# A change to a kernel

A Trainium2 kernel in raw Bass. Each change is traced through the code before it is run; then its result is given, and at the end why.

## The inputs

From the reference program:

~~~python
kernel_name = 'mk_perceiver_d2_seqx_r4_f7acd6'
~~~

The reference program's inputs, by name, type and shape:

~~~text
x: float32 [2, 256, 256]
ctx_1024: float32 [2, 4096, 256]
L0_xattn_Wq: float32 [256, 256]
L0_xattn_bq: float32 [256]
L0_xattn_Wk: float32 [256, 256]
L0_xattn_bk: float32 [256]
L0_attn_Wq: float32 [256, 256]
L0_attn_bq: float32 [256]
L0_attn_Wk: float32 [256, 256]
L0_attn_bk: float32 [256]
L0_attn_Wv: float32 [256, 256]
L0_attn_bv: float32 [256]
L0_attn_Wo: float32 [256, 256]
L0_attn_bo: float32 [256]
L0_attn_beta: float32 [1]
L0_ffn_cn_w1: float32 [256, 256]
L0_ffn_cn_b1: float32 [256]
L0_ffn_cn_w2: float32 [256, 128]
L0_ffn_cn_b2: float32 [128]
L0_ffn_cn_w3: float32 [128, 64]
L0_ffn_cn_b3: float32 [64]
L0_ffn_cn_w4: float32 [64, 1]
L0_ffn_cn_b4: float32 [1]
L0_ffn_gc_w1: float32 [256, 128]
L0_ffn_gc_b1: float32 [128]
L0_ffn_gc_w2: float32 [128, 64]
L0_ffn_gc_b2: float32 [64]
L0_ffn_gc_w3: float32 [64, 1]
L0_ffn_gc_b3: float32 [1]
L0_ffn_adaptive_range: float32 [1]
L1_xattn_Wq: float32 [256, 256]
L1_xattn_bq: float32 [256]
L1_xattn_Wk: float32 [256, 256]
L1_xattn_bk: float32 [256]
L1_xattn_Wv: float32 [256, 256]
L1_xattn_bv: float32 [256]
L1_attn_Q: float32 [16, 64, 256]
L1_attn_K: float32 [16, 64, 256]
L1_attn_VO: float32 [16, 256, 256]
L1_ffn_in_proj_w: float32 [768, 256]
L1_ffn_in_proj_b: float32 [768]
L1_ffn_out_proj_w: float32 [256, 256]
L1_ffn_out_proj_b: float32 [256]
L1_ffn_ln1_g: float32 [256]
L1_ffn_ln1_b: float32 [256]
L1_ffn_ln2_g: float32 [256]
L1_ffn_ln2_b: float32 [256]
L1_ffn_wg: float32 [256, 8]
L1_ffn_w1: float32 [8, 256, 1024]
L1_ffn_b1: float32 [8, 1024]
L1_ffn_w2: float32 [8, 1024, 256]
L1_ffn_b2: float32 [8, 256]
~~~

## The kernel

This version passes the check below. Parts that the changes do not touch are left out, as marked.

~~~python
from contextlib import ExitStack
from itertools import chain
import math
import numpy as np
import concourse.bass as bass
from concourse import mybir
ALU = mybir.AluOpType
ACT = mybir.ActivationFunctionType
AX = mybir.AxisListType
F32 = mybir.dt.float32
F16 = mybir.dt.float16
U32 = mybir.dt.uint32
P = 128
B, SEQ, D = 2, 256, 256
N = B * SEQ
NT = N // P
DC = D // P
# ... lines 18 to 20 left out
KT = CH // P
NG = B * NCH
NU = NT
# ... lines 24 to 35 left out
E6, FF, CAP = 8, 1024, 64
# ... lines 37 to 40 left out
COL = {n: i for i, n in enumerate(COLS)}
NORMS = [("x", 0), ("x", 1), ("a", 0), ("f", 0), ("a", 1), ("y", 0), ("f", 1), ("y", 1), ("l", 0), ("l", 1), ("m", 0),
         ("m", 1), ("m", 2)]
NORM = {n: i for i, n in enumerate(NORMS)}
# ... lines 45 to 77 left out
PE, ACTE, DVE = range(3)
# ... lines 79 to 96 left out
            (4, 8, 11, 13, 14, 15, 17, 18, 23, 24, 25, 26, 30, 30, 32, 33, 34, 35, 40, 45, 46, 50, 51, 53, 54, 56, 57,
             58,),
            (3, 3, 5, 13, 14, 15, 16, 18, 23, 23, 23, 24, 24, 28, 30, 33, 34, 40, 45, 49, 52, 53, 53, 55, 59, 59, 61,
             62,),
            (3, 4, 8, 10, 10, 12, 16, 18, 20, 21, 23, 24, 26, 27, 28, 30, 31, 34, 43, 45, 47, 49, 51, 53, 55, 56, 58,
             59,),
        ),
        (
            (76, 93, 94, 94, 97, 105, 109, 109, 109, 119, 120,),
            (80, 88, 89, 94, 100, 106, 114, 114, 114, 118, 118,),
            (70, 83, 91, 99, 103, 112, 113, 114, 116, 122, 123,),
        ),
    ),
)
BETWEEN = (
    "aayyayaaaayyyayaaayayyayya",
    "aaaayayayyaayyayayyayaaa",
    "yaaaayyayaayayyayayaayaaa",
)
def acc_bank(u):
    return 6 if u % 2 == 0 else 1
def side_banks(what, b=0):
    return (4, 5, 6) if (what, b) == ("a", 1) else (4, 5, 7) if what == "x" or (what, b) == ("l", 1) else (2, 3, 7)
def side_steps(engine, L, half, steps):
# ... lines 121 to 126 stand in the diff
        if fill and k in FILL_BETWEEN:
            fill(FILL_BETWEEN[k])
        next(side0 if which == "y" else attention1, None)
    for _ in chain(side0, attention1):
        pass
def ahead(order, i, n):
    j = i + n
    return order[j][1:] if 0 <= j < len(order) and order[j][0] == "A" else None
def finishes(order, i, n):
    j = i - n
    return order[j][1] if 0 <= j < len(order) and order[j][0] == "A" and order[j][2] == NCH - 1 else None
def build(nc, x, ctx, consts, cols, w_x, w_a, w_ao, b_a, w_f1, w_f2, w_f3, w_f4, w_g1, w_g2, w_g3, w_y, w_yv, b_yv,
          w_l, w_vo, w_in, w_out, rows6, w_gate, w_e1, b_e1, w_e2, b_e2, consts6, out):
    with ExitStack() as stack:
        def sb(name, shape, dt=F32):
            return stack.enter_context(nc.sbuf_tensor(name, shape, dt))
        sems = {}
        def s(name):
            if name not in sems:
                sems[name] = stack.enter_context(nc.semaphore(name))
            return sems[name]
        ps = stack.enter_context(nc.psum_tensor("ps", [P, 8, 512], F32))
        def bank(i, **dims):
            return ps[:, i, :] if not dims else ps[:, i, :].rearrange("p (a b) -> p a b", **dims)
        ctx_nat = sb("ctx_nat", [P, B * KV // P * D])
        ctx_tr = sb("ctx_tr", [P, DC * B * KV])
# ... lines 153 to 155 left out
        X = sb("X", [P, NT, D])
        pth = sb("pth", [P, 2, CH], F16)
        ptl = sb("ptl", [P, 2, CH], F16)
        qtl = sb("qtl", [P, 2, DC, N], F16)
# ... lines 160 to 173 left out
        CN = ctx_nat[:, :].bitcast(F16).rearrange("p (t h d) -> p t h d", h=2, d=D)
        CT = ctx_tr[:, :].bitcast(F16).rearrange("p (t h c k) -> p t h c k", h=2, c=DC, k=P)
        S = arena[:, 0:SRING * CH].rearrange("p (n k) -> p n k", n=SRING)
        pt3 = arena[:, SRING * CH:(SRING + 1) * CH].bitcast(F16).rearrange("p (h k) -> p h k", h=2)
# ... lines 178 to 183 left out
        ident16 = work[:, 3584:3648].bitcast(F16)
# ... lines 185 to 199 left out
        h1, h2, h3 = [in_chunks(a) for a in fA], fB, [a[0:64, 0:SEQ] for a in fA]
# ... lines 201 to 217 left out
        wl = ctx_nat[:, 4096:8192].bitcast(F16).rearrange("p (j h n) -> p j h n", j=H5 // 2, h=2)
        QK5 = ctx_tr[:, 0:8192].bitcast(F16).rearrange("p (h j i n) -> p h j i n", h=2, j=H5 // 2, i=2)
        xl5 = [a.bitcast(F16).rearrange("p (h t d) -> p h t d", h=2, t=2) for a in (wts[:, 0:512], ctx_tr[:, 10240:10752])]
        xT5 = work[:, 2560:3584].bitcast(F16).rearrange("p (h c n) -> p h c n", h=2, c=DC)
        P5 = ctx_tr[:, 8192:9216].rearrange("p (r t u) -> p r t u", r=2, t=2)
        oT5 = ctx_tr[:, 9216:10240].bitcast(F16).rearrange("p (r h c n) -> p r h c n", r=2, h=2, c=DC)
        vo = arena[:, :].bitcast(F16).rearrange("p (n h c d) -> p n h c d", n=H5, h=2, c=DC)
        vo_stage = work[:, 0:2048].rearrange("p (h c n) -> p h c n", h=4, c=DC)
        neg5 = work[:, 2048:2560].bitcast(F16).rearrange("p (r t u) -> p r t u", r=2, t=2)
        nb5, l5 = small[:, 40:44].rearrange("p (r t) -> p r t", r=2), small[:, 44:48].rearrange("p (r t) -> p r t", r=2)
        tail, rest = ctx_tr[:, 12288:16384], arena[:, 4096:8192]
        w1 = ctx_nat[:, :].rearrange("p (e c f) -> p e c f", e=E6, c=DC)
        w2 = [ctx_tr[:, 2048 * e:2048 * e + 2048] if e < 6 else arena[:, 2048 * (e - 6):2048 * (e - 5)] for e in range(E6)]
        w2 = [w.rearrange("p (f n) -> p f n", f=FC) for w in w2]
        w6i = work[:, 0:1536].rearrange("p (c n) -> p c n", c=DC)
        w6o = work[:, 1536:2048].rearrange("p (c n) -> p c n", c=DC)
        r6 = wts[:, 0:2048]
        b6i, b6o, ln1g, ln1b, ln2g, ln2b = (r6[:, a:z] for a, z in ((0, 768), (768, 1024), (1024, 1280), (1280, 1536),
                                                                    (1536, 1792), (1792, 2048)))
        b2r = wts[:, 2816:3840].rearrange("p (g n) -> p g n", g=E6 // 2)
        wgt = wts[:, 3840:3856].rearrange("p (c n) -> p c n", c=DC)
        b1c = wts[:, 3856:3920].rearrange("p (e f) -> p e f", e=E6)
        x0 = tail[:, 0:1024].rearrange("p (t d) -> p t d", t=NT)
        x0T = tail[:, 1024:2048].rearrange("p (c n) -> p c n", c=DC)
        o6 = tail[:, 2048:3072].rearrange("p (t d) -> p t d", t=NT)
        oT6 = tail[:, 3072:4096].rearrange("p (c n) -> p c n", c=DC)
        qkv = ctx_nat[:, 12288:15360].rearrange("p (t n) -> p t n", t=NT)
        prods = [ctx_nat[:, 15360:16384], rest[:, 2048:3072]]
        Sm = rest[:, 0:1024].bitcast(F16).rearrange("p (t n) -> p t n", t=NT)
        ST = rest[:, 1024:2048].bitcast(F16).rearrange("p (g n) -> p g n", g=E6 // 2)
        y1 = tail[:, 3072:4096].bitcast(F16).rearrange("p (h t d) -> p h t d", h=2, t=NT)
        disT = tail[:, 2048:3072].rearrange("p (c n) -> p c n", c=DC)
        yy = tail[:, 3072:4096].bitcast(F16).rearrange("p (g h n) -> p g h n", g=E6 // 2, h=2)
# ... lines 251 to 256 stand in the diff
        m_ = work[:, 2560:3072]
        bst4 = m_[:, 0:24].rearrange("p (t k) -> p t k", t=NT)
        mv4 = m_[:, 24:32].rearrange("p (t k) -> p t k", t=NT)
        rstd4, m8, gate, slot, mw, head, over = (m_[:, 32 + 4 * i:36 + 4 * i] for i in range(7))
        sc = m_[:, 64:96].rearrange("p (j l m h) -> p j l m h", j=2, l=2, m=2)
        smx = m_[:, 96:112].rearrange("p (j l h) -> p j l h", j=2, l=2)
        lg, e8, t8, u8 = (m_[:, 128 + 32 * i:160 + 32 * i].rearrange("p (t e) -> p t e", t=NT) for i in range(4))
        oh = m_[:, 256:272].bitcast(F16).rearrange("p (t e) -> p t e", t=NT)
        ones16, tris16 = (m_[:, 288 + 64 * i:352 + 64 * i].bitcast(F16) for i in range(2))
        x_tiles = x.rearrange("(t p) d -> p t d", p=P)
        ctx_tiles = ctx.rearrange("(g t p) d -> g p t d", p=P, t=KT)
        out_tiles = out.rearrange("(t p) d -> p t d", p=P)
        def in_step(i, p):
            k = i - H5
            return (i // 2, p) if k < 0 else (k % 8 // 2 * 2 + p, k // 8)
        def queries_times_keys(engine, j):
            q = qkv[:, j:NT:2, 0:256].unsqueeze(2).broadcast_to([P, 2, 2, D])
            k = qkv[:, j:NT:2, 256:512].unsqueeze(1).broadcast_to([P, 2, 2, D])
            return engine.tensor_tensor(prods[j].rearrange("p (l m d) -> p l m d", l=2, m=2), q, k, ALU.mult)
        block = stack.enter_context(nc.Block())
        @block.sync
        def _(sp):
            sp.dma_start(X[:, 0:2, :], x_tiles[:, 0:2]).then_inc(s("x_in0"), 16)
            sp.dma_start(const[:, :, :], consts).then_inc(s("const_in"), 16)
            sp.dma_start(col[:, :], cols).then_inc(s("const_in"), 16)
# ... lines 282 to 294 left out
                    if TURN_AT[t - PE_TURNS] == g:
                        sp.wait_ge(s("ctx_hi"), t + 1)
                        sp.wait_ge(s("ctx_lo"), t + 1)
                        turn_ctx(t)
                if g == 1:
                    sp.dma_start(X[:, 2:4, :], x_tiles[:, 2:4]).then_inc(s("x_in1"), 16)
                if g == LOADS_AT[0]:
                    sp.dma_start(wa, w_a).then_inc(s("wa_in"), 16)
                    sp.dma_start(wao, w_ao).then_inc(s("wa_in"), 16)
                    sp.dma_start(ba, b_a.partition_broadcast(P)).then_inc(s("wa_in"), 16)
                if g == LOADS_AT[1]:
                    for dst, src in ((wf1, w_f1), (wf2, w_f2), (wf3, w_f3), (wg1, w_g1),
                                     (wg2, w_g2), (w41[:, 0:1], w_f4), (w41[:, 1:2], w_g3)):
                        sp.dma_start(dst, src).then_inc(s("wf_in"), 16)
            for g in range(NG - 2, NG):
                sp.wait_ge(s("ctx_hi"), g + 1)
                sp.wait_ge(s("ctx_lo"), g + 1)
                turn_ctx(g)
            sp.wait_ge(s("px_qt"), B)
            sp.dma_start(wx, w_y).then_inc(s("wx_in"), 16)
            sp.wait_ge(s("px_qt"), B + 1)
            sp.dma_start(wyv, w_yv).then_inc(s("wyv_in"), 16)
            sp.dma_start(byv, b_yv.partition_broadcast(P)).then_inc(s("wyv_in"), 16)
            sp.wait_ge(s("av"), NJ + 2 * NCH)
# ... lines 319 to 325 stand in the diff
                    sp.wait_ge(s("vo_hi"), 2 * q - 2)
                    sp.wait_ge(s("vo_lo"), 2 * q - 2)
                sp.dma_start(vo_stage[:, 2 * (q % 2):2 * (q % 2) + 2], w_vo[2 * q:2 * q + 2].rearrange("h (c p) n -> p h c n", p=P))\
                    .then_inc(s("x_in%d" % (q % 2)), 16)
            sp.wait_ge(s("qt_lo"), 2 * B)
            load_vo(0)
            load_vo(1)
            sp.wait_ge(s("av"), 2 * NJ)
            for e in range(4, 6):
                load_w1(e)
            for q in range(2, H5 // 2):
                load_vo(q)
            sp.wait_ge(s("vo_hi"), H5)
            sp.wait_ge(s("vo_lo"), H5)
            for dst, src in ((w6i, w_in), (w6o, w_out), (wgt, w_gate), (b1c, b_e1)):
                sp.dma_start(dst, src).then_inc(s("w6_in"), 16)
            for e in range(E6):
                sp.dma_start(b2r[64 * (e % 2):64 * (e % 2) + 64, e // 2, :], b_e2[e].partition_broadcast(64)).then_inc(s("w6_in"), 16)
            sp.wait_ge(s("l_proj"), H5)
            sp.dma_start(work[:, 3072:3600], consts6).then_inc(s("w6_in"), 16)
            for e in range(4):
                load_w1(e)
            sp.wait_ge(s("l_pv"), H5)
            sp.dma_start(r6, rows6.partition_broadcast(P)).then_inc(s("w6_in"), 16)
# ... lines 350 to 359 left out
            load_w1(6)
            load_w1(7)
            for b in range(B):
                sp.wait_ge(s("x_final"), b + 1)
                sp.dma_start(out_tiles[:, 2 * b:2 * b + 2], X[:, 2 * b:2 * b + 2, :]).then_inc(s("stored"), 16)
            sp.wait_ge(s("stored"), 16 * B)
        @block.tensor
        def _(pe):
            def keep_busy(n, to):
                o = ones[:, :].bitcast(F16)
                for _ in range(n):
                    pe.matmul(ps[:, to, 0:SEQ], o[:, 0:P], o, start=True, stop=True, skip_group_check=True)
# ... lines 372 to 381 left out
            def project(what, b):
                k = (what == "y") * B + b
# ... lines 384 to 391 left out
                for e in range(DC):
                    for c in range(DC):
                        mm = pe.matmul(ps[:, b1, e * SEQ:(e + 1) * SEQ], wx[:, 0, c, e * P:(e + 1) * P], xnT[:, c, :],
# ... lines 395 to 403 left out
                for c in range(DC):
                    for e in range(DC):
                        mm = pe.matmul(ps[:, b2, c * SEQ:(c + 1) * SEQ], wx[:, 1, e, c * P:(c + 1) * P], qT[:, e, :],
# ... lines 407 to 409 left out
            def linear_attention(b):
# ... lines 411 to 429 left out
                for t in range(2):
                    pe.wait_ge(s("a_F"), 2 * b + t + 1)
                    for i, (o, f) in enumerate(((ps[:, b0, :], lambda r: F2[:, r, 0:512]), (ps[:, b1, :], lambda r: F2[:, r, 512:1024]),
# ... lines 433 to 453 left out
            def feed_forward(b):
# ... lines 455 to 461 left out
                for i in range(CYCLES):
# ... lines 463 to 465 left out
                    for m in range(2):
                        for c in range(DC):
                            mm = pe.matmul(ps[:, 7, 0:SEQ] if m and i else ps[:, 2, m * SEQ:(m + 1) * SEQ],
# ... lines 469 to 476 left out
                    for c in range(2):
                        pe.wait_ge(s("f_h1"), 2 * n + c + 1)
                        mm = pe.matmul(ps[:, 3, 0:SEQ], wf2[:, c, :], h1[b][:, c, :], start=(c == 0), stop=(c == 1))
# ... lines 480 to 485 left out
                    pe.matmul(ps[0:64, 3, SEQ:2 * SEQ], wf3, h2[b], start=True, stop=True).then_inc(s("f_3"), 1)
# ... lines 487 to 494 left out
                    pe.matmul(ps[:, 7, SEQ:2 * SEQ], wf4, h3[b], start=True, stop=True).then_inc(s("f_4"), 1)
# ... lines 496 to 503 left out
            def prep(g):
# ... lines 505 to 509 left out
                for h in range(2):
                    to = ps[:, 2 + h, :].bitcast(F16).rearrange("p (t c k) -> p t c k", t=KT, c=DC)
                    for t in range(KT):
                        for c in range(DC):
                            mm = pe.transpose(to[:, t, c, :], CN[:, g * KT + t, h, c * P:(c + 1) * P],
                                              ident16[:, :])
                mm.then_inc(s("ctT_ps"), 1)
            def scores(L, u, c, midway):
                n, b = L * NJ + u * NCH + c, u // 2
                if c == 0 and u % 2 == 0:
                    pe.wait_ge(s("qt_lo"), B * L + b + 1)
                    pe.wait_ge(s("qt_hi"), B * L + b + 1)
# ... lines 522 to 533 left out
                for i, (qh, kh) in enumerate(((0, 0), (0, 1), (1, 0))):
# ... lines 535 to 540 left out
            def turn(L, u, c):
# ... lines 542 to 546 left out
                else:
                    pe.wait_ge(s("qt_lo"), B)
# ... lines 549 to 551 left out
            def values(L, u, c, midway):
# ... lines 553 to 559 left out
                for i in range(KT):
# ... lines 561 to 563 left out
                    pe.matmul(ps[:, acc, :], PH[j % PRING][:, i * P:(i + 1) * P], CN[:, t].rearrange("p h d -> p (h d)"),
                              start=(c == 0 and i == 0), stop=False, skip_group_check=True)
                    mm = pe.matmul(ps[:, acc, 0:D], PL[j % PRING][:, i * P:(i + 1) * P], CN[:, t, 0, :],
                                   start=False, stop=(c == NCH - 1 and i == KT - 1), skip_group_check=True)
# ... lines 568 to 581 left out
            def project5(n):
# ... lines 583 to 588 left out
                for i in range(2):
                    for c in range(DC):
                        for k, (wh, xh) in enumerate(((0, 0), (0, 1), (1, 0))):
                            mm = pe.matmul(ps[:, projection_bank(n), i * SEQ:(i + 1) * SEQ],
                                           wl[:, j, wh, (2 * c + i) * P:(2 * c + i + 1) * P],
                                           xT5[:, xh, c, b * SEQ:(b + 1) * SEQ], start=(c == 0 and k == 0),
                                           stop=(c == DC - 1 and k == 2))
                mm.then_inc(s("l_proj"), 1)
            def attend(L, side_of):
                order = ORDER
                for i, (kind, u, c) in enumerate(order):
# ... lines 600 to 623 left out
            def low_rank_attention():
# ... lines 625 to 628 left out
                def scores5(i):
# ... lines 630 to 634 left out
                    for p in range(2):
                        j, t = in_step(i, p)
                        for n, (qh, kh) in enumerate(((0, 0), (0, 1), (1, 0))):
                            for e in range(2):
                                r = slice(64 * e, 64 * e + 64)
                                mm = pe.matmul(ps[:, e, p * SEQ:(p + 1) * SEQ],
                                               QK5[r, qh, j, 0, b * SEQ + t * P:b * SEQ + (t + 1) * P],
                                               QK5[r, kh, j, 1, b * SEQ:(b + 1) * SEQ], start=(n == 0), stop=(n == 2))
# ... lines 643 to 653 left out
                def mix5(i):
# ... lines 655 to 659 left out
                    for d in range(DC):
                        n = 0
                        for u in range(2):
                            pu = slice(u * SEQ, (u + 1) * SEQ)
                            for xh, pt in ((0, pth), (1, pth), (0, ptl)):
                                mm = pe.matmul(ps[:, 4 + i % 2, d * SEQ:(d + 1) * SEQ], xl5[b][:, xh, u, d * P:(d + 1) * P],
# ... lines 666 to 668 left out
                def out5(i):
# ... lines 670 to 674 left out
                    for p in range(2):
                        j, t = in_step(i, p)
                        h = 2 * j + i % 2
                        for c in range(DC):
                            for n, (oh, vh) in enumerate(((0, 0), (0, 1), (1, 0))):
                                mm = pe.matmul(ps[:, 6 + b, t * D:(t + 1) * D], oT5[:, i % 2, oh, c, p * P:(p + 1) * P],
                                               vo[:, h, vh, c, :], start=(i % H5 == 0 and p == 0 and c == 0 and n == 0),
                                               stop=(c == DC - 1 and n == 2 and (i == H5 - 1 or i % 8 == 7 and b == 1 and p == 1)),
                                               skip_group_check=True)
# ... lines 684 to 704 left out
            def turn_pair(src, n, n0, name, j):
                for c in range(DC):
                    for b in range(B):
# ... lines 708 to 710 left out
            def turn_latents(k, tiles, to):
                pe.wait_ge(s("xn"), NORM["m", k] + 1)
                for c in range(DC):
                    for n, t in enumerate(tiles):
                        mm = pe.transpose(ps[:, to, (c * len(tiles) + n) * P:(c * len(tiles) + n + 1) * P], x0[:, t, c * P:(c + 1) * P], ident)
                mm.then_inc(s("xn_turned"), 1)
            def leave_pair(j, b_turn, b_out):
# ... lines 718 to 721 left out
                for b in range(B):
# ... lines 723 to 728 left out
            def enter_last():
# ... lines 730 to 732 left out
                for n in range(6):
                    t, cols = n // 2, ((0, 512), (512, 768))[n % 2]
# ... lines 735 to 741 left out
                    for c in range(DC):
                        mm = pe.matmul(ps[:, 6, 0:cols[1] - cols[0]], x0T[:, c, t * P:(t + 1) * P], w6i[:, c, cols[0]:cols[1]],
# ... lines 744 to 760 left out
            def tiles_to_logits(j):
                pe.wait_ge(s("m_y1"), j + 1)
                turn_pair(x0, j, 4, "m_yT_ps", j)
                pe.wait_ge(s("m_yT"), j + 1)
                for t in (j, 2 + j):
                    for c in range(DC):
                        mm = pe.matmul(ps[:, 6, t * E6:(t + 1) * E6], x0T[:, c, t * P:(t + 1) * P], wgt[:, c, :],
                                       start=(c == 0), stop=(c == DC - 1))
                return mm
            def first_tiles():
                keep_busy(FILL[2], 2)
                tiles_to_logits(0)
                keep_busy(FILL[3], 2)
            def experts():
                keep_busy(FILL[4], 0)
                tiles_to_logits(1).then_inc(s("m_logit"), 1)
                keep_busy(12, 0)
                pe.wait_ge(s("m_oh"), 1)
                pe.wait_ge(s("id16"), 1)
                pe.matmul(ps[:, 7, 0:NT * E6], tris16, oh.rearrange("p t e -> p (t e)"), start=True, stop=False, skip_group_check=True)
                for k in range(1, NT):
                    mm = pe.matmul(ps[:, 7, k * E6:NT * E6], ones16, oh[:, 0:NT - k, :].rearrange("p t e -> p (t e)"),
                                   start=False, stop=(k == NT - 1), skip_group_check=True)
                mm.then_inc(s("m_cum"), 1)
# ... lines 785 to 811 stand in the diff
                                o = 64 * (e % 2)
                                mm = pe.matmul(ps[o:o + 64, f, :], disT[:, c, e * CAP:(e + 1) * CAP],
                                               w1[:, e, c, f * 512:(f + 1) * 512], start=(c == 0), stop=(c == DC - 1))
# ... lines 815 to 823 stand in the diff
                    mm.then_inc(s("m_hT_ps"), 1)
# ... lines 825 to 830 stand in the diff
                    for half in range(2):
                        pe.wait_ge(s("m_hT"), 2 * g + 1 + half)
                        for f in range(half * FC // 2, (half + 1) * FC // 2):
                            for e in pair:
                                o = 64 * (e % 2)
                                mm = pe.matmul(ps[o:o + 64, 4, 0:D], hT[g % 2][:, f, o:o + 64], w2[e][:, f, :],
# ... lines 837 to 853 stand in the diff
                        hidden(g + 1)
                    down(g)
                    if g:
                        combine(g - 1)
                combine(G - 1)
            pe.wait_ge(s("ones_set"), 1)
            keep_busy(40, 0)
            first = project("x", 0)
            for _ in range(4):
                next(first)
            prep(0)
            for _ in first:
                pass
            side0, attention1 = chain(linear_attention(0), feed_forward(0), project("y", 0)), linear_attention(1)
            attend(0, (project("x", 1), side0))
            between(PE, side0, attention1, lambda n: keep_busy(n, 0))
            side1, entry = chain(feed_forward(1), project("y", 1)), enter_low_rank()
            attend(1, (side1, entry))
            for _ in entry:
                pass
            low_rank_attention()
            last_attention()
            experts()
        @block.scalar
        def _(act):
            def project(what, b):
                k = (what == "y") * B + b
# ... lines 881 to 887 left out
                act.activation(qtl[:, 0, :, b * SEQ:(b + 1) * SEQ], bank(7, a=DC), ACT.Copy).then_inc(s("qt_hi"), 1)
                yield
            def linear_attention(b):
# ... lines 891 to 905 left out
                act.activation(t2, ps[:, side_banks("a", b)[0], :], ACT.Copy).then_inc(s("a_oT"), 1)
                yield
                yield
            def feed_forward(b):
# ... lines 910 to 912 left out
                for i in range(CYCLES):
# ... lines 914 to 918 left out
                    for m in range(2):
                        act.wait_ge(s("f_1"), 2 * n + (m + 1 if i else 2))
                        act.activation(h1[b][:, m, :], ps[:, 7, 0:SEQ] if m and i else ps[:, 2, m * SEQ:(m + 1) * SEQ], ACT.Gelu,
                                       bias=C("cn_b1_%d" % m)).then_inc(s("f_h1"), 1)
                    if i == 0:
                        act.wait_ge(s("f_g"), 3 * b + 1)
                        act.activation(g1s, ps[:, 7, 0:1], ACT.Gelu, bias=C("gc_b1"), scale=1.0 / SEQ).then_inc(s("f_gs"), 1)
                    yield
                    act.wait_ge(s("f_2"), n + 1)
                    act.activation(h2[b], ps[:, 3, 0:SEQ], ACT.Gelu, bias=C("cn_b2")).then_inc(s("f_h2"), 1)
# ... lines 929 to 933 left out
                    act.activation(h3[b], ps[0:64, 3, SEQ:2 * SEQ], ACT.Gelu, bias=C("cn_b3", 64)).then_inc(s("f_h3"), 1)
# ... lines 935 to 943 left out
                    act.activation(th[b], ps[:, 7, SEQ:2 * SEQ], ACT.Tanh, bias=b4h, scale=0.5).then_inc(s("f_th"), 1)
# ... lines 945 to 950 left out
            def cut_hi(g):
                act.wait_ge(s(loaded(g)[0]), loaded(g)[1])
                act.activation(CN[:, g * KT:(g + 1) * KT, 0, :], stage[slot_of(g)], ACT.Copy).then_inc(s("ctx_hi"), 1)
            def prep_out(g):
                act.wait_ge(s("ctT_ps"), g + 1)
                act.activation(CT[:, g * KT:(g + 1) * KT, 0], ps[:, 2, :].bitcast(F16).rearrange("p (t c k) -> p t c k", t=KT, c=DC),
                               ACT.Copy).then_inc(s("ctT_hi"), 1)
# ... lines 958 to 964 left out
            def pt_hi(L, u, c):
# ... lines 966 to 969 left out
                act.activation(PH[j % PRING], ps[:, 4 + j % 2, :], ACT.Copy).then_inc(s("pt_hi"), 1)
            def score_copy(L, u, c):
# ... lines 972 to 975 left out
                act.activation(S[:, n % SRING, :], ps[:, n % 2, :], ACT.Copy).then_inc(s("score_copied"), 1)
            def attend(L, side_of):
                order = ORDER
                for i, (kind, u, c) in enumerate(order):
# ... lines 980 to 993 left out
            def x_hi(b):
                act.wait_ge(s("xn"), NORM["l", b] + 1)
                act.activation(xl5[b][:, 0], xn, ACT.Copy).then_inc(s("l_x_hi"), 1)
            def xT_hi(b):
                act.wait_ge(s("xn_turned"), NORM["l", b] + 1)
                act.activation(xT5[:, 0, :, b * SEQ:(b + 1) * SEQ], bank(side_banks("l", b)[0], a=DC), ACT.Copy).then_inc(s("l_xT_hi"), 1)
            def enter_low_rank():
# ... lines 1001 to 1005 left out
                for j in range(H5 // 2):
                    act.wait_ge(s("wl_in%d" % (j // 2)), 16)
                    act.activation(wl[:, j, 0], wl_stage[:, j], ACT.Copy).then_inc(s("wl_hi"), 1)
                    yield
            def low_rank_attention():
                def vo_hi(h):
                    act.wait_ge(s("x_in%d" % (h // 2 % 2)), 16 * (h // 4 + 2))
                    act.activation(vo_stage[:, h % 4], vo_stage[:, h % 4], ACT.Copy, scale=VO_SCALE).then_inc(s("vo_scaled"), 1)
                    act.wait_ge(s("vo_scaled"), h + 1)
                    act.activation(vo[:, h, 0], vo_stage[:, h % 4], ACT.Copy).then_inc(s("vo_hi"), 1)
                act.wait_ge(s("av"), 2 * NJ)
                def projected(n):
                    b, j = n // (H5 // 2), n % (H5 // 2)
                    act.wait_ge(s("l_proj"), n + 1)
                    act.activation(QK5[:, 0, j, :, b * SEQ:(b + 1) * SEQ], bank(projection_bank(n), a=2), ACT.Copy).then_inc(s("l_hi"), 1)
# ... lines 1021 to 1025 left out
                def exp5(i):
# ... lines 1027 to 1029 left out
                    for t in range(2):
                        act.activation(P5[:, i % 2, t, :], ps[:, i % 2, t * SEQ:(t + 1) * SEQ], ACT.Exp, bias=nb5[:, i % 2, t:t + 1],
                                       scale=1.0 / 16, accum_out=l5[:, i % 2, t:t + 1]).then_inc(s("l_exp"), 1)
                def hi5(i):
# ... lines 1034 to 1036 left out
                    act.activation(pth[:, i % 2, :], ps[:, 2 + i % 2, :], ACT.Copy).then_inc(s("l_pt_hi"), 1)
                def oT(i):
# ... lines 1039 to 1041 left out
                    act.activation(oT5[:, i % 2, 0], bank(4 + i % 2, a=DC), ACT.Copy).then_inc(s("l_ot_hi"), 1)
# ... lines 1043 to 1056 left out
                    for _ in range(LAST_AT[ACTE].count(2 * i) + LAST_AT[ACTE].count(2 * i + 1)):
                        next(early, None)
            def leave_pair(j, b_turn):
                act.wait_ge(s("m_sub"), j + 1)
                act.activation(sc[:, j], sc[:, j], ACT.Exp, scale=HD6 ** -0.5).then_inc(s("m_exp"), 1)
                yield
                act.wait_ge(s("m_oT_ps"), j + 1)
                act.activation(by_batch(oT6, j), ps[:, b_turn, :].rearrange("p (c b n) -> p c b n", c=DC, b=B), ACT.Copy)\
                    .then_inc(s("m_oT"), 1)
                yield
            def last_part():
                def y_hi(g):
                    act.wait_ge(s("m_ys"), g + 1)
                    act.activation(yy[:, g, 0], ys, ACT.Copy).then_inc(s("m_y_hi"), 1)
                second = leave_pair(1, 7)
                next(second)
                for j in range(2):
                    act.wait_ge(s("m_yT_ps"), j + 1)
                    act.activation(by_batch(x0T, j), ps[:, 4 + j, :].rearrange("p (c b n) -> p c b n", c=DC, b=B), ACT.Copy)\
                        .then_inc(s("m_yT"), 1)
                    if j == 0:
                        next(second)
                    else:
                        for k in range(2):
# ... lines 1081 to 1091 stand in the diff
                        act.wait_ge(s("m_hT_ps"), g - 1)
# ... lines 1093 to 1098 stand in the diff
            act.activation(becol, C("beta"), ACT.Exp).then_inc(s("becol"), 1)
            act.wait_ge(s("becol"), 1)
            act.wait_ge(s("halves"), 1)
            cut_hi(0)
            cut_hi(1)
            prep_out(0)
            for _ in project("x", 0):
                pass
            side0, attention1 = chain(linear_attention(0), feed_forward(0), project("y", 0)), linear_attention(1)
            attend(0, (project("x", 1), side0))
            between(ACTE, side0, attention1)
            side1, entry = chain(feed_forward(1), project("y", 1)), enter_low_rank()
            attend(1, (side1, entry))
            for _ in entry:
                pass
            low_rank_attention()
            last_part()
        @block.gpsimd
        def _(pool):
            def layernorm(what, b):
                pool.wait_ge(s("var"), NORM[what, b] + 1)
                nh = col[:, COL["neghalf"]:COL["neghalf"] + 1].broadcast_to([P, 2])
                pool.tensor_tensor(rstd[:, :], mv[:, :, 1], nh, ALU.pow).then_inc(s("rstd"), 1)
# ... lines 1122 to 1137 left out
            for b in range(B):
# ... lines 1139 to 1169 left out
            biases(0, slice(0, 2))
            layernorm("m", 1)
            biases(1, slice(2, 3))
# ... lines 1173 to 1175 left out
            for k, pair in enumerate((slice(0, NT, 2), slice(1, NT, 2), slice(0, 2), slice(2, 4))):
                pool.wait_ge(s("m_var"), k + 1)
                pool.tensor_tensor(rstd4[:, pair], mv4[:, pair, 1], nh, ALU.pow).then_inc(s("m_rstd"), 1)
                if k == 0:
                    biases(2, slice(3, 4))
        @block.vector
        def _(dve):
# ... lines 1183 to 1193 left out
            def layernorm(what, b, to=None, tiles=None):
                k = NORM[what, b]
                to = xn_of(what, b) if to is None else to
# ... lines 1197 to 1199 left out
                for t, x in enumerate(tiles):
# ... lines 1201 to 1210 left out
                for t, x in enumerate(tiles):
                    last = dve.tensor_scalar(to[:, t, :], X[:, x, :], mv[:, t, 0:1], rstd[:, t:t + 1],
# ... lines 1213 to 1218 left out
            def project(what, b):
                k = (what == "y") * B + b
# ... lines 1221 to 1229 left out
                for e in range(DC):
                    last = dve.tensor_scalar(qT[:, e, :], ps[:, b1, e * SEQ:(e + 1) * SEQ], C("%s_bq%d" % (what, e)), None, ALU.add)
# ... lines 1232 to 1234 left out
                r = slice(2 * b, 2 * b + 2)
# ... lines 1236 to 1240 left out
                dve.tensor_tensor(qtl[:, 1, :, b * SEQ:(b + 1) * SEQ], bank(b2, a=DC), qtl[:, 0, :, b * SEQ:(b + 1) * SEQ],
                                  ALU.subtract).then_inc(s("qt_lo"), 1)
                yield
            def linear_attention(b):
# ... lines 1245 to 1271 left out
                for t in range(2):
# ... lines 1273 to 1275 left out
                    for half in range(2):
                        hs = slice(half * 32, half * 32 + 32)
# ... lines 1278 to 1327 left out
            def prep_out(g):
                dve.wait_ge(s("ctT_ps"), g + 1)
                dve.tensor_copy(CT[:, g * KT:(g + 1) * KT, 1].rearrange("p t c k -> p t (c k)").bitcast(U32),
                                ps[:, 3, :].bitcast(U32).rearrange("p (t k) -> p t k", t=KT)).then_inc(s("ctT_lo"), 1)
# ... lines 1332 to 1370 left out
            def attend(L, side_of):
                order = ORDER
                for i, (kind, u, c) in enumerate(order):
# ... lines 1374 to 1397 left out
            def x_turned(b):
                dve.wait_ge(s("l_xT_hi"), b + 1)
                cols = slice(b * SEQ, (b + 1) * SEQ)
                dve.tensor_tensor(xT5[:, 1, :, cols], bank(side_banks("l", b)[0], a=DC), xT5[:, 0, :, cols], ALU.subtract)\
# ... lines 1402 to 1410 left out
            def low_rank_attention():
                def projected(n):
                    b, j = n // (H5 // 2), n % (H5 // 2)
                    cols = slice(b * SEQ, (b + 1) * SEQ)
                    dve.wait_ge(s("l_hi"), n + 1)
                    dve.tensor_tensor(QK5[:, 1, j, :, cols], bank(projection_bank(n), a=2), QK5[:, 0, j, :, cols], ALU.subtract)\
# ... lines 1417 to 1428 left out
                def max5(i):
                    dve.wait_ge(s("l_score%d" % (i % 2)), i // 2 + 1)
                    for t in range(2):
                        dve.tensor_scalar(neg5[:, i % 2, t, :], ps[:, i % 2, t * SEQ:(t + 1) * SEQ], -1.0 / 16, 3.0e38, ALU.mult, ALU.min,
# ... lines 1433 to 1460 left out
                def enter_last():
                    dve.tensor_copy(ones16, ones[:, :])
                    dve.tensor_copy(tris16, tris)
                    dve.tensor_copy(id16, ident).then_inc(s("id16"), 1)
                    leave(0, slice(0, 2), H5)
# ... lines 1466 to 1470 left out
                    leave(1, slice(0, 1), H5 + 8)
# ... lines 1472 to 1501 left out
                leave(1, slice(1, 2), 2 * H5)
# ... lines 1503 to 1516 left out
            def values6(j):
# ... lines 1518 to 1523 left out
                for m in range(2):
                    a = sc[:, j, :, m, :].unsqueeze(3).broadcast_to([P, 2, H6, HD6])
                    v = qkv[:, 2 * m + j, 512:768].rearrange("p (h d) -> p h d", h=H6).unsqueeze(1).broadcast_to([P, 2, H6, HD6])
                    to = o6[:, j:NT:2, :] if m == 0 else part
                    o = dve.tensor_tensor(to.rearrange("p l (h d) -> p l h d", h=H6), a, v, ALU.mult)
                link(o)
                publish(dve.tensor_tensor(o6[:, j:NT:2, :], o6[:, j:NT:2, :], part, ALU.add), "m_o")
            def residual(j, n):
                dve.wait_ge(s("m_out"), j + 1)
                dve.wait_ge(s("x_bo"), B + 2 + j)
                xs = x0[:, j:NT:2, :]
                link(dve.tensor_tensor(xs, xs, bank(n, a=2), ALU.add))
                norm_stats(x0, j, (j, 2 + j))
            def norm_stats(a, k, tiles):
# ... lines 1538 to 1543 left out
                pair = slice(tiles[0], tiles[1] + 1, tiles[1] - tiles[0])
                dve.tensor_scalar(mv4[:, pair, 1], mv4[:, pair, 1], EPS, None, ALU.add).then_inc(s("m_var"), 1)
            def norm_apply(a, k, tiles, g, to, beta):
# ... lines 1547 to 1551 left out
                for t in tiles:
                    o = dve.scalar_tensor_tensor(to[:, t, :], a[:, t, :], rstd4[:, t:t + 1], beta(t), ALU.mult, ALU.add)
# ... lines 1554 to 1567 left out
            def experts():
                for j in range(2):
                    dve.wait_ge(s("m_y1_hi"), j + 1)
                    dve.tensor_tensor(y1[:, 1, j:NT:2, :], x0[:, j:NT:2, :], y1[:, 0, j:NT:2, :], ALU.subtract).then_inc(s("m_y1_lo"), 1)
                dve.wait_ge(s("m_logit"), 1)
                by_e = lambda a: a.unsqueeze(2).broadcast_to([P, NT, E6])
                by_t = lambda a: a.unsqueeze(1).broadcast_to([P, NT, E6])
                link(dve.tensor_copy(lg, ps[:, 6, 0:NT * E6].rearrange("p (t e) -> p t e", t=NT)))
                link(dve.tensor_reduce(m8, lg, AX.X, ALU.max))
                dve.tensor_tensor(e8, lg, by_e(m8), ALU.subtract).then_inc(s("m_sub8"), 1)
                link(dve.tensor_tensor(t8, lg, by_e(m8), ALU.is_equal))
                link(dve.tensor_tensor(t8, t8, by_t(rev), ALU.mult))
                link(dve.tensor_reduce(mw, t8, AX.X, ALU.max))
                publish(dve.tensor_tensor(oh, t8, by_e(mw), ALU.is_equal), "m_oh")
                link(dve.tensor_tensor(u8, oh, by_t(e64), ALU.mult))
                link(dve.tensor_reduce(head, u8, AX.X, ALU.add))
                dve.wait_ge(s("m_cum"), 1)
                link(dve.tensor_tensor(t8, ps[:, 7, 0:NT * E6].rearrange("p (t e) -> p t e", t=NT), oh, ALU.mult))
                link(dve.tensor_reduce(slot, t8, AX.X, ALU.add))
                dve.tensor_scalar(over, slot, float(CAP), 4096.0, ALU.is_ge, ALU.mult)
                link(dve.tensor_tensor(head, slot, head, ALU.add))
                link(dve.tensor_tensor(slot, head, over, ALU.add))
                for t in range(NT):
                    dve.tensor_scalar(Sm[:, t, :], iota, slot[:, t:t + 1], None, ALU.is_equal).then_inc(s("m_S"), 1)
# ... lines 1592 to 1604 stand in the diff
                    dve.wait_ge(s("m_h"), 2 * g + 1)
                    if g >= 2:
                        dve.wait_ge(s("m_hT_ps"), g - 1)
                    dve.tensor_copy(hh[g % 2][:, 512:1024], ps[:, 1, :]).then_inc(s("m_h"), 1)
                def hT_out(g):
                    dve.wait_ge(s("m_hT_ps"), g + 1)
                    for f in range(2):
                        bias = b1c[:, 2 * g:2 * g + 2, 4 * f:4 * f + 4].rearrange("p e f -> p f e").unsqueeze(3)\
                            .broadcast_to([P, 4, 2, 64])
                        dve.tensor_tensor(hT[g % 2][:, 4 * f:4 * f + 4, :].rearrange("p f (e n) -> p f e n", e=2),
                                          ps[:, 2 + f, :].rearrange("p (f e n) -> p f e n", f=4, e=2), bias, ALU.add)\
                            .then_inc(s("m_hT"), 1)
                def y_out(g):
                    dve.wait_ge(s("m_y_ps"), g + 1)
                    publish(dve.tensor_tensor(ys, ps[:, 4, 0:D], b2r[:, g, :], ALU.add), "m_ys")
# ... lines 1620 to 1625 stand in the diff
                        h_out(g + 1)
                    y_out(g)
                for b in range(B):
                    dve.wait_ge(s("m_comb"), b + 1)
                    tiles = (2 * b, 2 * b + 1)
                    for t in tiles:
                        o = dve.scalar_tensor_tensor(x0[:, t, :], ps[:, 6 + b, (t % 2) * D:(t % 2 + 1) * D], gate[:, t:t + 1],
                                                     x0[:, t, :], ALU.mult, ALU.add)
                    link(o)
                    norm_stats(x0, 2 + b, tiles)
                dve.wait_ge(s("x_beta"), 3)
                for b in range(B):
                    last_norm = norm_apply(x0, 2 + b, (2 * b, 2 * b + 1), ln2g, X, lambda t: X[:, t, :])
                    next(last_norm)
                    next(last_norm).then_inc(s("x_final"), 1)
            dve.memset(ones[:, :], 1.0).then_inc(s("ones_set"), 1)
            dve.wait_ge(s("const_in"), 32)
            dve.tensor_copy(ident16[:, :], ident)
            dve.memset(tenth, 0.1)
            dve.tensor_scalar(b4h, C("cn_b4"), 0.5, None, ALU.mult)
            dve.tensor_scalar(cA7, C("ar"), 0.7, None, ALU.mult)
            dve.tensor_scalar(cB, C("ar"), 0.3, None, ALU.mult)
            dve.tensor_scalar(b3h, C("gc_b3"), 0.5, None, ALU.mult).then_inc(s("halves"), 1)
            first = project("x", 0)
# ... lines 1650 to 1669 left out
def lay_out(x, ctx_1024, **w):
# ... lines 1671 to 1673 left out
    a["ctx"] = ctx_1024.reshape(B * KV, D)
# ... lines 1675 to 1679 left out
    a["cols"] = np.stack([
# ... lines 1681 to 1699 left out
    a["w_e1"] = w["L1_ffn_w1"]
    a["b_e1"] = w["L1_ffn_b1"].reshape(E6, FC, P).transpose(2, 0, 1)
    a["w_e2"] = w["L1_ffn_w2"]
    a["b_e2"] = w["L1_ffn_b2"]
    a["consts6"] = np.broadcast_to(cat([np.arange(512), 8 - np.arange(8), CAP * np.arange(8)]).astype(np.float32), (P, 528))
    return {n: np.ascontiguousarray(v) for n, v in a.items()}
def kernel(**inputs):
# ... lines 1707 to 1714 left out
    return r.results[0]["out"].reshape(B, SEQ, D)
~~~

## The check

Each version is built for the chip and then run in the instruction-level simulator with its race detector on. The run must end, and the outputs must be finite and agree with the reference within bounds. A version can fail by a data race, a semaphore race, a deadlock, NaN or inf, wrong values, a read of memory that it has not written, or a refusal by the build. The simulator fills memory that was never written with NaN and refuses most reads of bytes that still belong to an earlier tile.

## Change 1, to the kernel above

~~~diff
--- before.py
+++ after.py
@@ -121,6 +121,7 @@
     for which in range(2):
         for _ in range(SIDE_AT[L][which][engine].count(half)):
             next(steps[which], None)
+FIRST_PAIR, OTHERS = slice(0, 2 * CAP), slice(2 * CAP, E6 * CAP)
 FILL_BETWEEN = {0: 8, 3: 6, 11: 52, 12: 6, 13: 16, 20: 8}
 def between(engine, side0, attention1, fill=None):
     for k, which in enumerate(BETWEEN[engine]):
@@ -251,6 +252,7 @@
         hh = [tail[:, 1024:2048], work[:, 3072:4096]]
         hT = [rest[:, 2048 + 1024 * i:3072 + 1024 * i].rearrange("p (f n) -> p f n", f=FC) for i in range(2)]
         ys = rest[:, 0:256]
+        turned_places = lambda g: ps[:, 4 + g // 2, SEQ * (g % 2):SEQ * (g % 2 + 1)].bitcast(F16)
         iota, rev, e64 = work[:, 3072:3584], work[:, 3584:3592], work[:, 3592:3600]
         by_batch = lambda a, j: a.rearrange("p c (b t n) -> p c b t n", b=B, t=2)[:, :, :, j, :]
         id16 = s2[:, 0:64].bitcast(F16)
@@ -319,7 +321,7 @@
             for j in range(4):
                 sp.dma_start(wl_stage[:, 2 * j:2 * j + 2], w_l[:, 2 * j:2 * j + 2].rearrange("p j c n -> p j (c n)"))\
                     .then_inc(s("wl_in%d" % j), 16)
-            load_w1 = lambda e: sp.dma_start(w1[:, e], w_e1[e].rearrange("(c p) f -> p c f", p=P)).then_inc(s("w1_in%d" % e), 16)
+            load_w1 = lambda e: sp.dma_start(w1[:, e], w_e1[e].rearrange("(c p) f -> p c f", p=P)).then_inc(s("w1_in%d" % (e // 2)), 16)
             load_w2 = lambda e: sp.dma_start(w2[e], w_e2[e].rearrange("(f p) d -> p f d", p=P)).then_inc(s("w2_in%d" % e), 16)
             def load_vo(q):
                 if q >= 2:
@@ -785,27 +787,28 @@
                 keep_busy(12, 0)
                 pe.wait_ge(s("m_y1_lo"), 2)
                 pe.wait_ge(s("id16"), 1)
-                for t in range(NT):
-                    pe.wait_ge(s("m_S"), t + 1)
-                    for c in range(DC):
-                        for h in range(2):
-                            mm = pe.matmul(ps[:, c, :], y1[:, h, t, c * P:(c + 1) * P], Sm[:, t, :], start=(t == 0 and h == 0),
-                                           stop=(t == NT - 1 and h == 1))
-                        if t == NT - 1:
-                            mm.then_inc(s("m_dis_ps"), 1)
-                for g in range(E6 // 2):
-                    to = ps[:, 2 + g, 0:SEQ].bitcast(F16)
+                for cols in FIRST_PAIR, OTHERS:
                     for t in range(NT):
-                        mm = pe.transpose(to[:, t * P:(t + 1) * P], Sm[:, t, g * P:(g + 1) * P], id16)
-                    mm.then_inc(s("m_ST_ps"), 1)
+                        pe.wait_ge(s("m_S"), t + 1)
+                        for c in range(DC):
+                            for h in range(2):
+                                mm = pe.matmul(ps[:, 6 + c, cols], y1[:, h, t, c * P:(c + 1) * P], Sm[:, t, cols],
+                                               start=(t == 0 and h == 0), stop=(t == NT - 1 and h == 1), skip_group_check=True)
+                            if t == NT - 1:
+                                mm.then_inc(s("m_dis_ps"), 1)
+                def turn_places():
+                    for g in range(E6 // 2):
+                        for t in range(NT):
+                            mm = pe.transpose(turned_places(g)[:, t * P:(t + 1) * P], Sm[:, t, g * P:(g + 1) * P], id16)
+                        mm.then_inc(s("m_ST_ps"), 1)
                 def hidden(g):
-                    if g == 0:
-                        pe.wait_ge(s("m_dis"), 2)
-                    else:
+                    if g < 2:
+                        pe.wait_ge(s("m_dis0"), g + 1)
+                        pe.wait_ge(s("m_dis1"), g + 1)
+                    if g:
                         pe.wait_ge(s("m_h"), 2 * g)
                     pair = (2 * g, 2 * g + 1)
-                    for e in pair:
-                        pe.wait_ge(s("w1_in%d" % e), 16)
+                    pe.wait_ge(s("w1_in%d" % g), 32)
                     for f in range(2):
                         for c in range(DC):
                             for e in pair:
@@ -815,9 +818,7 @@
                     mm.then_inc(s("m_h_ps"), 1)
                 def turn_hidden(g):
                     pe.wait_ge(s("m_h"), 2 * g + 2)
-                    if g == 0:
-                        pe.wait_ge(s("m_ST"), 4)
-                    else:
+                    if g:
                         pe.wait_ge(s("m_hT"), 2 * g)
                     for f in range(FC):
                         mm = pe.transpose(ps[:, 2 + f // 4, (f % 4) * P:(f % 4 + 1) * P], hh[g % 2][:, f * P:(f + 1) * P], ident)
@@ -825,6 +826,8 @@
                 def down(g):
                     if g:
                         pe.wait_ge(s("m_y"), g)
+                    else:
+                        pe.wait_ge(s("m_ST"), 4)
                     pair = (2 * g, 2 * g + 1)
                     for e in pair:
                         pe.wait_ge(s("w2_in%d" % e), 16 * (1 + (e < SLOTS - 2) * DEEP // SLOTS))
@@ -837,17 +840,18 @@
                                                start=(f == 0), stop=(f == FC - 1), skip_group_check=True)
                     mm.then_inc(s("m_y_ps"), 1)
                 def combine(g):
-                    pe.wait_ge(s("m_y"), g + 1)
-                    for b in range(B):
-                        for t in (2 * b, 2 * b + 1):
-                            for h in range(2):
+                    for h in range(2):
+                        pe.wait_ge(s("m_y_hi" if h == 0 else "m_y"), g + 1)
+                        for b in range(B):
+                            for t in (2 * b, 2 * b + 1):
                                 mm = pe.matmul(ps[:, 6 + b, (t % 2) * D:(t % 2 + 1) * D], ST[:, g, t * P:(t + 1) * P], yy[:, g, h],
                                                start=(g == 0 and t % 2 == 0 and h == 0), stop=(g == E6 // 2 - 1 and h == 1),
                                                skip_group_check=True)
-                        if g == E6 // 2 - 1:
-                            mm.then_inc(s("m_comb"), 1)
+                            if g == E6 // 2 - 1 and h == 1:
+                                mm.then_inc(s("m_comb"), 1)
                 G = E6 // 2
                 hidden(0)
+                turn_places()
                 for g in range(G):
                     turn_hidden(g)
                     if g + 1 < G:
@@ -1081,11 +1085,12 @@
                             act.activation(y1[:, 0, k:NT:2, :], x0[:, k:NT:2, :], ACT.Copy).then_inc(s("m_y1_hi"), 1)
                 act.wait_ge(s("m_sub8"), 1)
                 act.activation(e8, e8, ACT.Exp).then_inc(s("m_exp8"), 1)
-                act.wait_ge(s("m_dis_ps"), 1)
-                act.activation(disT[:, 0, :], ps[:, 0, :], ACT.Copy).then_inc(s("m_dis"), 1)
-                for g in (0, 2):
+                for k, cols in enumerate((FIRST_PAIR, OTHERS)):
+                    act.wait_ge(s("m_dis_ps"), 2 * k + 1)
+                    act.activation(disT[:, 0, cols], ps[:, 6, cols], ACT.Copy).then_inc(s("m_dis0"), 1)
+                def places(g):
                     act.wait_ge(s("m_ST_ps"), g + 1)
-                    act.activation(ST[:, g, :], ps[:, 2 + g, 0:SEQ].bitcast(F16), ACT.Copy).then_inc(s("m_ST"), 1)
+                    act.activation(ST[:, g, :], turned_places(g), ACT.Copy).then_inc(s("m_ST"), 1)
                 for g in range(E6 // 2):
                     act.wait_ge(s("m_h_ps"), g + 1)
                     if g >= 2:
@@ -1093,6 +1098,9 @@
                     act.activation(hh[g % 2][:, 0:512], ps[:, 0, :], ACT.Copy).then_inc(s("m_h"), 1)
                     if g:
                         y_hi(g - 1)
+                    else:
+                        places(0)
+                        places(2)
                 y_hi(E6 // 2 - 1)
             C = lambda name, n=P: col[0:n, COL[name]:COL[name] + 1]
             act.wait_ge(s("const_in"), 32)
@@ -1592,13 +1600,9 @@
                 dve.wait_ge(s("m_exp8"), 1)
                 link(dve.tensor_reduce(gate, e8, AX.X, ALU.add))
                 link(dve.reciprocal(gate, gate))
-                dve.wait_ge(s("m_dis_ps"), 2)
-                dve.wait_ge(s("m_dis"), 1)
-                dve.tensor_copy(disT[:, 1, :], ps[:, 1, :]).then_inc(s("m_dis"), 1)
-                for g in (1, 3):
-                    dve.wait_ge(s("m_ST_ps"), g + 1)
-                    dve.wait_ge(s("m_ST"), g)
-                    dve.tensor_copy(ST[:, g, :].bitcast(U32), ps[:, 2 + g, 0:SEQ].bitcast(U32)).then_inc(s("m_ST"), 1)
+                for k, cols in enumerate((FIRST_PAIR, OTHERS)):
+                    dve.wait_ge(s("m_dis_ps"), 2 * k + 2)
+                    dve.tensor_copy(disT[:, 1, cols], ps[:, 7, cols]).then_inc(s("m_dis1"), 1)
                 G = E6 // 2
                 def h_out(g):
                     dve.wait_ge(s("m_h_ps"), g + 1)
@@ -1620,6 +1624,10 @@
                     dve.wait_ge(s("m_y_hi"), g + 1)
                     dve.tensor_tensor(yy[:, g, 1], ys, yy[:, g, 0], ALU.subtract).then_inc(s("m_y"), 1)
                 h_out(0)
+                for g in (1, 3):
+                    dve.wait_ge(s("m_ST_ps"), g + 1)
+                    dve.wait_ge(s("m_ST"), g)
+                    dve.tensor_copy(ST[:, g, :].bitcast(U32), turned_places(g).bitcast(U32)).then_inc(s("m_ST"), 1)
                 for g in range(G):
                     hT_out(g)
                     if g + 1 < G:
~~~

### Trace

1. Hunks in order.
 - `FIRST_PAIR, OTHERS`: columns 0:128 and 128:512 (CAP 64, E6 8).
 - `turned_places(g)`: bank 4 for g 0,1 and bank 5 for g 2,3, in halves of 256 words.
 - `load_w1`: semaphore `w1_in%d` of e // 2.
 - PE dispatch: banks 6 + c instead of 0 and 1, in two column passes; `turn_places()` is now a function; `hidden` waits on `m_dis0`, `m_dis1` and `w1_in` at 32.
 - `turn_hidden`, `down`: the `m_ST` wait moves to `down(0)`.
 - `combine`: h becomes the outer loop, with waits on `m_y_hi` and then `m_y`; then `turn_places()` is called after `hidden(0)`.
 - ACT: two column copies of bank 6 into disT, then `places(0)`, `places(2)` after its first hidden copy.
 - DVE: two column copies of bank 7; places 1 and 3 after `h_out(0)`.

2. Weight semaphore. Each `w1_in` gets two DMAs of 16: experts 4,5 on 2; 0,1 on 0; 2,3 on 1; 6,7 on 3. `pe.wait_ge(s("w1_in%d" % g), 32)` asks for the complete sum. Can a partial mixture satisfy it? No: 32 is the total of both, so both have landed. The Trainium skill's DMA page warns about two in-flight DMAs on one semaphore when the wait is for less than all of them; here it is for all. Closed.

3. First use of banks 6 and 7. Bank 6 held logits, bank 7 the cumulative counts. DVE reads bank 6 in `tensor_copy(lg, ...)` and bank 7 in the product with `oh`, and a chain of `link` calls leads from those to `slot` and to the `m_S` increments. PE waits `m_S` >= 1 before writing either bank. Closed by `pe.wait_ge(s("m_S"), t + 1)`.

4. Accumulation flags in bank 6. Pass 1 writes columns 0:128 for t = 0..3, h = 0,1, start on (0,0), and completes at t = 3. Pass 2 starts again at t = 0, h = 0, clearing bits over the bank. Does that harm pass 1? Only bits are cleared, the data stay, and pass 1 gets no further matmul. The sums are right.

5. Order between pass 2 and the readers of pass 1. PE, at t = 3 of pass 1: c = 0 finishes bank 6 and increments `m_dis_ps` to 1; c = 1 finishes bank 7 and makes it 2. Pass 2 follows at once: `pe.wait_ge(s("m_S"), 1)` is already met because `m_S` is 4, and the matmul goes to `ps[:, 6, 128:512]`.
 ACT, in parallel: `act.wait_ge(s("m_dis_ps"), 1)`, then `act.activation(disT[:, 0, cols], ps[:, 6, cols], ...)` on columns 0:128 of bank 6.
 Does PE wait for that copy before pass 2? The increment is `m_dis0`; its only wait is `pe.wait_ge(s("m_dis0"), g + 1)` in `hidden`, which PE reaches after all of pass 2. So nothing orders ACT's read of bank 6 against PE's write of bank 6, all 128 partitions on both sides.
 The bytes are disjoint, but the Trainium skill's PSUM page says two engines on the same bank and quadrant collide even in disjoint columns, and the hardware does not arbitrate. The same happens in bank 7: DVE waits `m_dis_ps` >= 2 and reads columns 0:128 while PE writes 128:512.

6. Is overlap likely in time as well? After `m_dis_ps` = 1 PE has two 128-column matmuls into bank 7, then 384-column matmuls into bank 6, two per tile for four tiles. ACT's copy begins as soon as its wait is met, and by the cost table lasts about (172 + 128) / 1.2 = 250 ns. Two small matmuls take 110 to 215 ns, so the copy and the first pass 2 matmuls on bank 6 meet. In bank 7 DVE's copy starts as pass 2 starts, with matmuls on banks 6 and 7 alternating. Overlap is close to certain unless DVE or ACT is late; DVE comes from the gate reciprocal, ACT from `e8`, and pass 2 lasts over a microsecond.

7. The replaced form. Before, `m_dis_ps` was raised on the last matmul of each bank, and PE then moved on to banks 2..5, so ACT on bank 0 and PE never shared a bank. The old order therefore gave the separation by bank that the new passes lose.

8. Turned places. `turned_places(0)` and `(1)` share bank 4. PE writes g = 0, raises `m_ST_ps` to 1, and goes on to g = 1 in bank 4. ACT `places(0)` waits `m_ST_ps` >= 1 only, so its read of bank 4's low half is unordered with the transposes of the high half. ACT is first busy with its 512-column copy of bank 0, so an overlap in time is less sure here. `places(2)` at `m_ST_ps` >= 3 meets g = 3 in bank 5 in the same way. DVE's g = 1 read waits `m_ST_ps` >= 2 and `m_ST` >= 1, when bank 4 is finished and ACT is out of it; g = 3 is likewise clear at `m_ST` >= 3.

9. Semaphore `m_ST`. DVE's wait for 1 can be met only by `places(0)`, since DVE's own increment comes after it. Its wait for 3 needs `places(0)`, its own and `places(2)`. `down(0)` needs all four. No ambiguity.

10. Deadlock. PE: `hidden(0)`, `turn_places`, then `m_h` >= 2. ACT gives `m_h` 1, then runs places; DVE gives `m_h` 2 in `h_out(0)`, then places 1 and 3, then `hT_out(0)`. `down(0)` waits `m_ST` 4 and `m_hT`, both of which precede any wait on `down`. No cycle.

11. Later reuse. `down(0)` writes bank 4 after `m_ST` 4. `turn_hidden(0)` uses banks 2 and 3, which the places no longer occupy. `ys` lies over Sm; it is written after `m_y_ps`, behind `turn_places` in PE order. `combine(0)` writes banks 6 and 7 after `hidden(1)` has waited for both disT counters at 2.

12. `combine` order. For g = 0, h = 0: t = 0 starts bank 6, t = 1 finds clear bits and overwrites; h = 1 accumulates. `m_comb` is raised per b at the last g and h = 1; b = 0 is then finished in bank 6 while PE writes bank 7. `yy[:, g, 0]` is covered by `m_y_hi`, `yy[:, g, 1]` by `m_y`. Closed.

13. Weighing. Values, semaphores and progress hold. The first fault met is step 5: ACT reads columns 0:128 of bank 6, and DVE those of bank 7, while PE writes 128:512 of the same bank with no wait between. Step 8 repeats it in banks 4 and 5. The expected failure is a PSUM bank conflict; the remaining doubt is whether the detector works by bank or by byte.

Verdict before the run: it fails with a data race (chance of passing: 12 in 100).

### Result

The version failed with a data race.

~~~text
PsumBankConflict: PSUM bank conflict (core 0): Activation READ(ps) and the earlier PE WRITE(ps) both use PSUM bank 6, partitions 0-31, and nothing orders them: the earlier instruction is PE instruction #3112 and engine Activation is only synchronized with PE instructions through #3096.
Prior Instruction I-4135 :  PE Matmult out=[dt.float32@ps_set+3200:[[4096, 128], [1, 384]]] in=[dt.float16@arena_set+9856:[[16384, 128], [1, 384]], dt.float16@ctx_tr_set+32512:[[32768, 128], [1, 128]]] start_tensor_calc=False stop_tensor_calc=True tile_size=(128, 128) tile_position=(0, 0)  update:S[m_dis_ps]++1
Current Instruction I-5445 : ACT Activation wait:S[m_dis_ps]>=1 out=[dt.float32@ctx_tr_set+14336:[[16384, 128], [1, 128]]] in=[dt.float32@ps_set+3072:[[4096, 128], [1, 128]], 0, 1, 0] func=ActivationFunctionType.Copy  update:S[m_dis0]++1
~~~

## Trying a fix

Step 5 found this fault: Activation I-5445 waits only `m_dis_ps` >= 1 and reads 128 columns at ps+3072, while PE #3112 writes 384 at ps+3200, both in bank 6. The passes need separate banks; step 8's slip in banks 4 and 5 needs a later wait.

~~~diff
--- before.py
+++ after.py
@@ -788,10 +788,10 @@
                 pe.wait_ge(s("m_y1_lo"), 2)
                 pe.wait_ge(s("id16"), 1)
-                for cols in FIRST_PAIR, OTHERS:
+                for k, cols in enumerate((FIRST_PAIR, OTHERS)):
                     for t in range(NT):
                         pe.wait_ge(s("m_S"), t + 1)
                         for c in range(DC):
                             for h in range(2):
-                                mm = pe.matmul(ps[:, 6 + c, cols], y1[:, h, t, c * P:(c + 1) * P], Sm[:, t, cols],
+                                mm = pe.matmul(ps[:, 6 * k + c, cols], y1[:, h, t, c * P:(c + 1) * P], Sm[:, t, cols],
                                                start=(t == 0 and h == 0), stop=(t == NT - 1 and h == 1), skip_group_check=True)
                             if t == NT - 1:
@@ -1088,7 +1088,7 @@
                 for k, cols in enumerate((FIRST_PAIR, OTHERS)):
                     act.wait_ge(s("m_dis_ps"), 2 * k + 1)
-                    act.activation(disT[:, 0, cols], ps[:, 6, cols], ACT.Copy).then_inc(s("m_dis0"), 1)
+                    act.activation(disT[:, 0, cols], ps[:, 6 * k, cols], ACT.Copy).then_inc(s("m_dis0"), 1)
                 def places(g):
-                    act.wait_ge(s("m_ST_ps"), g + 1)
+                    act.wait_ge(s("m_ST_ps"), g + 2)
                     act.activation(ST[:, g, :], turned_places(g), ACT.Copy).then_inc(s("m_ST"), 1)
                 for g in range(E6 // 2):
@@ -1603,5 +1603,5 @@
                 for k, cols in enumerate((FIRST_PAIR, OTHERS)):
                     dve.wait_ge(s("m_dis_ps"), 2 * k + 2)
-                    dve.tensor_copy(disT[:, 1, cols], ps[:, 7, cols]).then_inc(s("m_dis1"), 1)
+                    dve.tensor_copy(disT[:, 1, cols], ps[:, 6 * k + 1, cols]).then_inc(s("m_dis1"), 1)
                 G = E6 // 2
                 def h_out(g):
~~~

The first pair now uses banks 0 and 1, which `hidden(0)` overwrites only after both first copies; the others keep banks 6 and 7 until `combine(0)`, behind both second copies. `places(0)` and `places(2)` wait for 2 and 4, when their bank is finished, and PE reaches 4 without waiting for them. No count changes and no bank is new to this phase. The remaining risk is a hidden fault in the moved `m_ST` copies or in `combine`, which looks small. Chance of passing: 90 in 100.

The patched version passed the check.

The run confirms that the patched version passes; it was not run on a chip. The patch cures both faults that the code shows, while the separate first-pair pass stays. It gives up the overlap of `places(0)` with the g = 1 transposes and of `places(2)` with g = 3. No run left the wait hunk out, so the need for it rests on the code. The forecast's "No count changes" holds for increments; two wait thresholds rise.

## Why change 1 failed

The deciding rule comes from the message and the Trainium skill's PSUM page: two engines on one bank and quadrant conflict even at disjoint columns when nothing orders their accesses. Here nothing orders ACT's read of the first columns of bank 6 against PE's second pass into that bank. Before the change each dispatch bank was finished before its copy began, and each turned group had a bank of its own, `2 + g`.

A chip would be exposed too wherever the accesses overlap in time: the page reports `PSUM_COLLISION` and wrong reads. Not run.

The trace in hindsight. The verdict was right. Step 5 decided it, with the very pair the message names.

The result settles step 13's doubt: the detector reports by bank and partitions, since the columns 0:128 and 128:512 are disjoint. Step 6's overlap in time was an estimate and was not needed, because the message rests on missing order.

The DVE pair in bank 7 (step 5) and the ACT reads in banks 4 and 5 (step 8) are not named by the message; the code shows them equally unordered. The patched version has neither: the first pass moves to banks 0 and 1, and ACT's reads of turned places wait until both groups of their bank are written.

To carry over. When one accumulation in a PSUM bank is split into column passes so that a reader can start early, check that the producer's next pass goes to another bank or quadrant, or waits for that reader; disjoint columns of one bank and quadrant do not separate two engines.
